# A change to a kernel

A Trainium2 kernel in Tile for eight cores. Each change is traced through the code before it is run; then its result is given, and at the end why.

## The inputs

From the reference program:

~~~python
kernel_name = 'mk_prb_d1_jaxref_r4_8826d1'
_drawn_inputs = setup_float32
def setup_float32(seed: int=0):
    np.random.seed(seed)
    _w = jnp.asarray
    def _L0_attn_setup():
        import jax, jax.numpy as jnp
        import numpy as np
        DT_RANK = 64
        D_STATE = 16
        DIM_INNER = 256
        IN_FEATURES = 256
        def _combine(c1, c2):
            a1, b1 = c1
            a2, b2 = c2
            return (a1 * a2, a2 * b1 + b2)
        key = jax.random.key(0)
        ks = jax.random.split(key, 4)
        B, L = (4, 512)
        x = jax.random.normal(ks[0], (B, L, IN_FEATURES), dtype=jnp.float32)
        W_deltaBC = jax.random.normal(ks[1], (DT_RANK + 2 * D_STATE, IN_FEATURES), dtype=jnp.float32) / np.sqrt(IN_FEATURES)
        W_dt = jax.random.normal(ks[2], (DIM_INNER, DT_RANK), dtype=jnp.float32) / np.sqrt(DT_RANK)
        b_dt = jax.random.normal(ks[3], (DIM_INNER,), dtype=jnp.float32) * 0.01
        A_log = jnp.log(jnp.tile(jnp.arange(1, D_STATE + 1, dtype=jnp.float32), (DIM_INNER, 1)))
        D_param = jnp.ones((DIM_INNER,), dtype=jnp.float32)
        return {'x': x, 'W_deltaBC': W_deltaBC, 'W_dt': W_dt, 'b_dt': b_dt, 'A_log': A_log, 'D_param': D_param}
    _L0_attn_in = _L0_attn_setup()
    def _L0_ffn_setup():
        import jax, jax.numpy as jnp
        import numpy as np
        B, S, H, E, K, F = (4, 512, 256, 8, 128, 1024)
        key = jax.random.key(0)
        k0, k1, k2, k3 = jax.random.split(key, 4)
        sc = lambda d: 1.0 / np.sqrt(d).astype(np.float32)
        return {'x': jax.random.normal(k0, (B, S, H), jnp.float32), 'Wg': jax.random.normal(k1, (E, H), jnp.float32) * sc(H), 'W1': jax.random.normal(k2, (E, H, F), jnp.float32) * sc(H), 'b1': jnp.zeros((E, F), jnp.float32), 'W2': jax.random.normal(k3, (E, F, H), jnp.float32) * sc(F), 'b2': jnp.zeros((E, H), jnp.float32)}
    _L0_ffn_in = _L0_ffn_setup()
    _d = {'L0_attn_x': _L0_attn_in['x'], 'L0_attn_W_deltaBC': _L0_attn_in['W_deltaBC'], 'L0_attn_W_dt': _L0_attn_in['W_dt'], 'L0_attn_b_dt': _L0_attn_in['b_dt'], 'L0_attn_A_log': _L0_attn_in['A_log'], 'L0_attn_D_param': _L0_attn_in['D_param'], 'L0_ffn_Wg': _L0_ffn_in['Wg'], 'L0_ffn_W1': _L0_ffn_in['W1'], 'L0_ffn_b1': _L0_ffn_in['b1'], 'L0_ffn_W2': _L0_ffn_in['W2'], 'L0_ffn_b2': _L0_ffn_in['b2']}
    _x0 = _d['L0_attn_x']
    _d['L0_attn_x'] = jax.random.normal(jax.random.fold_in(jax.random.key(0), 1), (32, 512, 256), dtype=_x0.dtype)
    del _x0
    return _d
def setup_float32(seed=0):
    import zlib
    import numpy as np
    out = dict(_drawn_inputs(seed))
    spreads = {'L0_attn_D_param': (1.0, 0.2), 'L0_ffn_b1': (0.0, 0.8), 'L0_ffn_b2': (0.0, 0.764)}
    factors = {'L0_attn_b_dt': 8.0}
    for name, (base, spread) in spreads.items():
        noise = np.random.default_rng([zlib.crc32(name.encode()), seed]).standard_normal(out[name].shape)
        drawn = base * np.exp(spread * noise) if base else spread * noise
        out[name] = jnp.asarray(drawn.astype(out[name].dtype))
    for name, factor in factors.items():
        out[name] = (out[name] * factor).astype(out[name].dtype)
    return out
def setup_inputs():
    return {k: jnp.asarray(v).astype(jnp.bfloat16) for k, v in setup_float32(0).items()}
~~~

## The kernel

This version passes the check below.

~~~python
import concourse.bass as bass
import concourse.tile as tile
from concourse import mybir
from contextlib import ExitStack
dt = mybir.dt
bf = dt.bfloat16
f32 = dt.float32
u32 = dt.uint32
ALU = mybir.AluOpType
AF = mybir.ActivationFunctionType
ET = mybir.EngineType
NB, L, H = 4, 512, 256
E, KS, F = 8, 128, 1024
NS = 16
NT = NB * L // 128
EPS = 1e-5
LOOK = 12
def input_shard_spec():
    return {"L0_attn_x": (("core_a", "core_b", "hbm"), None, None)}
def kernel(tc, ins, outs):
    nc = tc.nc
    V, S, G, T, D = nc.vector, nc.scalar, nc.gpsimd, nc.tensor, nc.sync
    x_in = ins["L0_attn_x"]
    out = outs[0]
    with ExitStack() as st:
        cp = st.enter_context(tc.tile_pool(name="const", bufs=1))
        rp = st.enter_context(tc.tile_pool(name="rot", bufs=3))
        dp = st.enter_context(tc.tile_pool(name="dr", bufs=1, space=bass.MemoryType.DRAM))
        pb = st.enter_context(tc.tile_pool(name="pb", bufs=3, space=bass.MemoryType.PSUM))
        py = st.enter_context(tc.tile_pool(name="py", bufs=2, space=bass.MemoryType.PSUM))
        pf = st.enter_context(tc.tile_pool(name="pf", bufs=3, space=bass.MemoryType.PSUM))
        def pft(shape, dtype):
            return pf.tile(shape, dtype, name="pf", tag="pf")
        xt = cp.tile([128, NT, H], bf, name="xt")
        for b in range(NB):
            D.dma_start(out=xt[:, b * 4:(b + 1) * 4, :], in_=x_in[b].rearrange("(j p) h -> p j h", p=128))
        wn = cp.tile([96, H], bf, name="wn")
        S.dma_start(out=wn[:], in_=ins["L0_attn_W_deltaBC"][:, :])
        wg = cp.tile([8, H], bf, name="wg")
        S.dma_start(out=wg[:], in_=ins["L0_ffn_Wg"][:, :])
        wdt = cp.tile([128, 2, 64], bf, name="wdt")
        S.dma_start(out=wdt[:], in_=ins["L0_attn_W_dt"][:, :].rearrange("(t p) r -> p t r", p=128))
        vec = cp.tile([68, 128], bf, name="vec")
        S.dma_start(out=vec[0:2, :], in_=ins["L0_attn_b_dt"][:].rearrange("(t p) -> t p", p=128))
        S.dma_start(out=vec[2:4, :], in_=ins["L0_attn_D_param"][:].rearrange("(t p) -> t p", p=128))
        S.dma_start(out=vec[4:68, :], in_=ins["L0_ffn_b1"][:, :].rearrange("e (t p) -> (e t) p", p=128))
        alog = cp.tile([128, 2, NS], bf, name="alog")
        S.dma_start(out=alog[:], in_=ins["L0_attn_A_log"][:, :].rearrange("(t p) s -> p t s", p=128))
        b2r = cp.tile([1, E, H], bf, name="b2r")
        S.dma_start(out=b2r[:], in_=ins["L0_ffn_b2"][:, :].unsqueeze(0))
        ones = cp.tile([128, 128], bf, name="ones")
        V.memset(ones[:], 1.0)
        idb = cp.tile([128, 128], bf, name="idb")
        G.affine_select(out=idb[:], in_=ones[:], pattern=[[-1, 128]], compare_op=ALU.is_equal, fill=0.0, base=0, channel_multiplier=1)
        idf = cp.tile([128, 128], f32, name="idf")
        V.tensor_copy(out=idf[:], in_=idb[:])
        boff = cp.tile([128, NB, E], f32, name="boff")
        G.iota(boff[:], pattern=[[L, NB], [0, E]], base=0, channel_multiplier=0, allow_small_or_imprecise_dtypes=True)
        mhalf = cp.tile([128, 4], f32, name="mhalf")
        V.memset(mhalf[:], -0.5)
        wT = cp.tile([128, 2, 96], bf, name="wT")
        wdT = cp.tile([64, 2, 128], bf, name="wdT")
        wgT = cp.tile([128, 2, 8], bf, name="wgT")
        vecT = cp.tile([128, 68], f32, name="vecT")
        ps = pft([128, 1024], bf)
        for h in range(2):
            T.transpose(ps[:, h * 96:(h + 1) * 96], wn[:, h * 128:(h + 1) * 128], idb[0:96, 0:96])
            T.transpose(ps[0:64, 256 + h * 128:256 + (h + 1) * 128], wdt[:, h, :], idb[:])
            T.transpose(ps[:, 512 + h * 8:512 + (h + 1) * 8], wg[:, h * 128:(h + 1) * 128], idb[0:8, 0:8])
        T.transpose(ps[:, 640:708], vec[:], idb[0:68, 0:68])
        V.tensor_copy(out=wgT[:], in_=ps[:, 512:528].rearrange("p (t c) -> p t c", t=2))
        V.tensor_copy(out=wT[:], in_=ps[:, 0:192].rearrange("p (t c) -> p t c", t=2))
        V.tensor_copy(out=wdT[:], in_=ps[0:64, 256:512].rearrange("p (t c) -> p t c", t=2))
        V.tensor_copy(out=vecT[:], in_=ps[:, 640:708])
        wTd = cp.tile([128, 2, 80], bf, name="wTd")
        V.tensor_copy(out=wTd[:, :, 0:64], in_=wT[:, :, 0:64])
        V.tensor_copy(out=wTd[:, :, 64:80], in_=wT[:, :, 80:96])
        A = cp.tile([128, 2, NS], f32, name="A")
        S.activation(out=A[:], in_=alog[:], func=AF.Exp)
        V.tensor_scalar(out=A[:], in0=A[:], scalar1=-1.0, scalar2=None, op0=ALU.mult)
        dD = cp.tile([128, 2, 128], bf, name="dD")
        for t in range(2):
            V.tensor_scalar(out=dD[:, t, :], in0=idb[:], scalar1=vecT[:, 2 + t:3 + t], scalar2=None, op0=ALU.mult)
        swg = cp.tile([128, 8], f32, name="swg")
        ps = pft([128, 512], f32)
        for h in range(2):
            T.matmul(ps[:, 0:8], lhsT=ones[:], rhs=wgT[:, h, :], start=h == 0, stop=h == 1)
        V.tensor_copy(out=swg[:], in_=ps[:, 0:8])
        st6 = cp.tile([128, NT, 6], f32, name="st6")
        mv = cp.tile([128, NT, 2], f32, name="mv")
        rstd = cp.tile([128, NT], f32, name="rstd")
        xn = cp.tile([128, NT, H], bf, name="xn")
        xT = cp.tile([128, 2, NB * L], bf, name="xT", tag="tmp")
        xnT = cp.tile([128, 2, NB * L], bf, name="xnT")
        lg = cp.tile([128, NT, 8], f32, name="lg")
        xnd = dp.tile([NB * L, H], bf, name="xnd")
        yacc = [dp.tile([L, H], f32, name="yacc%d" % b) for b in range(NB)]
        for b in range(NB):
            for h in range(2):
                p2 = pft([128, 512], bf)
                for j in range(4):
                    T.transpose(p2[:, j * 128:(j + 1) * 128], xt[:, b * 4 + j, h * 128:(h + 1) * 128], idb[:])
                S.copy(out=xT[:, h, b * L:(b + 1) * L], in_=p2[:])
            for t in range(b * 4, b * 4 + 4):
                V.bn_stats(out=st6[:, t, :], in_=xt[:, t, :])
                V.bn_aggr(out=mv[:, t, :], in_=st6[:, t, :])
            sl = slice(b * 4, b * 4 + 4)
            V.tensor_scalar(out=rstd[:, sl], in0=mv[:, sl, 1], scalar1=EPS, scalar2=None, op0=ALU.add)
            G.tensor_tensor(out=rstd[:, sl], in0=rstd[:, sl], in1=mhalf[:], op=ALU.pow)
            for t in range(b * 4, b * 4 + 4):
                V.tensor_scalar(out=xn[:, t, :], in0=xt[:, t, :], scalar1=mv[:, t, 0:1], scalar2=rstd[:, t:t + 1], op0=ALU.subtract, op1=ALU.mult)
        p2 = pft([128, 512], f32)
        for t in range(NT):
            for h in range(2):
                T.matmul(p2[:, t * 8:(t + 1) * 8], lhsT=xT[:, h, t * 128:(t + 1) * 128], rhs=wgT[:, h, :], start=h == 0, stop=h == 1)
        tmp = cp.tile([128, NT, 8], f32, name="tmp1")
        mxe = cp.tile([128, NT], f32, name="mxe")
        V.tensor_tensor(out=tmp[:], in0=mv[:, :, 0:1].to_broadcast([128, NT, 8]), in1=swg[:].unsqueeze(1).to_broadcast([128, NT, 8]), op=ALU.mult)
        V.tensor_tensor(out=lg[:], in0=p2[:, 0:NT * 8].rearrange("p (t s) -> p t s", t=NT), in1=tmp[:], op=ALU.subtract)
        V.tensor_tensor(out=lg[:], in0=lg[:], in1=rstd[:].unsqueeze(2).to_broadcast([128, NT, 8]), op=ALU.mult)
        V.tensor_reduce(out=mxe[:], in_=lg[:], axis=mybir.AxisListType.X, op=ALU.max)
        V.tensor_tensor(out=lg[:], in0=lg[:], in1=mxe[:].unsqueeze(2).to_broadcast([128, NT, 8]), op=ALU.subtract)
        S.activation(out=lg[:], in_=lg[:], func=AF.Exp)
        V.tensor_reduce(out=mxe[:], in_=lg[:], axis=mybir.AxisListType.X, op=ALU.add)
        V.reciprocal(out=mxe[:], in_=mxe[:])
        gt = cp.tile([128, 4, NB, 8], f32, name="gt")
        V.tensor_tensor(out=gt[:].rearrange("p j b e -> p b j e"), in0=lg[:].rearrange("p (b j) e -> p b j e", b=NB),
                        in1=mxe[:].rearrange("p (b j) -> p b j", b=NB).unsqueeze(3).to_broadcast([128, NB, 4, 8]), op=ALU.mult)
        gw = cp.tile([32, L], f32, name="gw")
        p1 = pft([128, 512], f32)
        for j in range(4):
            T.transpose(p1[0:32, j * 128:(j + 1) * 128], gt[:, j, :, :].rearrange("p b e -> p (b e)"), idf[:])
        V.tensor_copy(out=gw[:], in_=p1[0:32, :])
        gsort = cp.tile([32, KS], f32, name="gsort")
        isort = cp.tile([32, KS], u32, name="isort")
        for r in range(16):
            c = slice(r * 8, r * 8 + 8)
            V.max(out=gsort[:, c], in_=gw[:])
            V.max_index(out=isort[:, c], in_max=gsort[:, c], in_values=gw[:])
            if r < 15:
                V.match_replace(out=gw[:], in_to_replace=gsort[:, c], in_values=gw[:], imm_value=-1.0)
        isf = cp.tile([32, KS], f32, name="isf")
        V.tensor_copy(out=isf[:], in_=isort[:])
        p1 = pft([128, 512], f32)
        T.transpose(p1[:, 0:32], isf[:], idf[0:32, 0:32])
        T.transpose(p1[:, 32:64], gsort[:], idf[0:32, 0:32])
        idl = cp.tile([128, 32], u32, name="idl")
        idg = cp.tile([128, 32], u32, name="idg")
        gs = cp.tile([128, 32], f32, name="gs")
        V.tensor_copy(out=idl[:], in_=p1[:, 0:32])
        V.tensor_tensor(out=idg[:], in0=p1[:, 0:32], in1=boff[:].rearrange("p b e -> p (b e)"), op=ALU.add)
        V.tensor_copy(out=gs[:], in_=p1[:, 32:64])
        dlc = cp.tile([80, NB * L], bf, name="dlc")
        Bt = cp.tile([128, NT, NS], f32, name="Bt")
        cdr = dp.tile([16, NB * L], bf, name="cdr")
        delta = cp.tile([128, 2, NB * L], bf, name="delta")
        dx = cp.tile([128, 2, NB * L], bf, name="dx", tag="tmp")
        dxT = cp.tile([128, NT, H], bf, name="dxT")
        with tc.high_priority():
            for b in range(NB):
                sl = slice(b * L, (b + 1) * L)
                for h in range(2):
                    p1 = pft([128, 512], bf)
                    for j in range(4):
                        T.transpose(p1[:, j * 128:(j + 1) * 128], xn[:, b * 4 + j, h * 128:(h + 1) * 128], idb[:])
                    S.copy(out=xnT[:, h, sl], in_=p1[:])
                p1 = pft([128, 512], f32)
                for h in range(2):
                    T.matmul(p1[0:80, :], lhsT=wTd[:, h, :], rhs=xnT[:, h, sl], start=h == 0, stop=h == 1)
                V.tensor_copy(out=dlc[:, sl], in_=p1[0:80, :])
                D.dma_start(out=cdr[:, sl], in_=dlc[64:80, sl])
                for t in range(2):
                    p1 = pft([128, 512], f32)
                    T.matmul(p1[:], lhsT=wdT[:, t, :], rhs=dlc[0:64, sl], start=True, stop=True)
                    S.activation(out=delta[:, t, sl], in_=p1[:], func=AF.Softplus, bias=vecT[:, t:t + 1])
                p1 = pft([128, 512], f32)
                for j in range(4):
                    for h in range(2):
                        T.matmul(p1[:, j * NS:(j + 1) * NS], lhsT=xnT[:, h, b * L + j * 128:b * L + (j + 1) * 128], rhs=wT[:, h, 64:80], start=h == 0, stop=h == 1)
                V.tensor_copy(out=Bt[:, b * 4:b * 4 + 4, :], in_=p1[:, 0:4 * NS].rearrange("p (t s) -> p t s", t=4))
                V.tensor_tensor(out=dx[:, :, sl], in0=delta[:, :, sl], in1=xnT[:, :, sl], op=ALU.mult)
                for t in range(2):
                    p1 = pft([128, 512], bf)
                    for j in range(4):
                        T.transpose(p1[:, j * 128:(j + 1) * 128], dx[:, t, b * L + j * 128:b * L + (j + 1) * 128], idb[:])
                    S.copy(out=dxT[:, b * 4:(b + 1) * 4, t * 128:(t + 1) * 128], in_=p1[:].rearrange("p (j c) -> p j c", j=4))
        for b in range(NB):
            D.dma_start(out=xnd[b * L:(b + 1) * L, :].rearrange("(j p) h -> p j h", p=128), in_=xn[:, b * 4:b * 4 + 4, :])
            G.dma_start(out=yacc[b][:, :].rearrange("(j p) h -> p j h", p=128), in_=xt[:, b * 4:b * 4 + 4, :])
        rows, exT, hT, wts = {}, {}, {}, {}
        def x_load(e):
            w = rp.tile([128, 4096], bf, name="w", tag="w", bufs=3)
            w1 = w[:, 0:2048].rearrange("p (t f) -> p t f", t=2)
            w2 = w[:, 2048:4096].rearrange("p (t f) -> p t f", t=8)
            D.dma_start(out=w1, in_=ins["L0_ffn_W1"][e].rearrange("(t p) f -> p t f", p=128))
            D.dma_start(out=w2, in_=ins["L0_ffn_W2"][e].rearrange("(t p) f -> p t f", p=128))
            wts[e] = (w1, w2)
            r = rp.tile([128, NB, H], bf, name="rows", tag="rows", bufs=2)
            for b in range(NB):
                G.indirect_dma_start(out=r[:, b, :], out_offset=None, in_=xnd[:, :], in_offset=bass.IndirectOffsetOnAxis(ap=idg[:, b * 8 + e:b * 8 + e + 1], axis=0))
            rows[e] = r
        def x_tr(e):
            p1 = pft([128, 1024], bf)
            for h in range(2):
                for b in range(NB):
                    T.transpose(p1[:, (h * 4 + b) * 128:(h * 4 + b + 1) * 128], rows[e][:, b, h * 128:(h + 1) * 128], idb[:])
            x = rp.tile([128, 1024], bf, name="exT", tag="exT", bufs=2)
            S.copy(out=x[:], in_=p1[:])
            exT[e] = x
        def x_l1(e):
            w1 = wts[e][0]
            hT[e] = []
            for f in range(8):
                p1 = pft([128, 512], f32)
                for h in range(2):
                    T.matmul(p1[:], lhsT=w1[:, h, f * 128:(f + 1) * 128], rhs=exT[e][:, h * 512:(h + 1) * 512], start=h == 0, stop=h == 1)
                ht = rp.tile([128, 512], bf, name="ht", tag="ht", bufs=10)
                S.activation(out=ht[:], in_=p1[:], func=AF.Gelu_apprx_tanh, bias=vecT[:, 4 + e * 8 + f:5 + e * 8 + f])
                hT[e].append(ht)
        def x_l2(e):
            w2 = wts[e][1]
            o = rp.tile([128, NB, H], bf, name="oE", tag="oE", bufs=2)
            for bb in range(2):
                p1 = pft([128, 512], f32)
                for b in (bb * 2, bb * 2 + 1):
                    q = p1[:, (b % 2) * H:(b % 2 + 1) * H]
                    for f in range(8):
                        T.matmul(q, lhsT=hT[e][f][:, b * 128:(b + 1) * 128], rhs=w2[:, f, :], start=f == 0, stop=False)
                    T.matmul(q, lhsT=ones[0:1, :], rhs=b2r[0:1, e, :], start=False, stop=True)
                    V.tensor_scalar(out=o[:, b, :], in0=q, scalar1=gs[:, b * 8 + e:b * 8 + e + 1], scalar2=None, op0=ALU.mult)
                    G.indirect_dma_start(out=yacc[b][:, :], out_offset=bass.IndirectOffsetOnAxis(ap=idl[:, b * 8 + e:b * 8 + e + 1], axis=0), in_=o[:, b, :], in_offset=None, compute_op=ALU.add)
        units = []
        for b in range(NB - 1):
            for q in range(4):
                for t in range(2):
                    for s in range(q * 4, q * 4 + 4):
                        units.append((b, q, t, s))
        for t in range(2):
            for s in range(NS):
                units.append((NB - 1, s // 4, t, s))
        cbt, dgt, yp, yss, mine = {}, {}, {}, {}, {}
        def prep(b, q):
            if b >= NB or (b, q) in cbt:
                return
            c = rp.tile([128, 4, L], bf, name="cb", tag="cb", bufs=5)
            D.dma_start(out=c[:], in_=cdr[q * 4:q * 4 + 4, b * L:(b + 1) * L].partition_broadcast(128))
            cbt[b, q] = c
            g = rp.tile([128, 4, 4, 128], bf, name="dg", tag="dg", bufs=5)
            for j in range(4):
                G.affine_select(out=g[:, j], in_=Bt[:, b * 4 + j, q * 4:q * 4 + 4].unsqueeze(2).to_broadcast([128, 4, 128]), pattern=[[0, 4], [-1, 128]], compare_op=ALU.is_equal, fill=0.0, base=0, channel_multiplier=1)
            dgt[b, q] = g
        def unit(i):
            b, q, t, s = units[i]
            prep(b, q)
            a = rp.tile([128, L], bf, name="a", tag="a", bufs=LOOK)
            S.activation(out=a[:], in_=delta[:, t, b * L:(b + 1) * L], func=AF.Exp, scale=A[:, t, s:s + 1])
            with tc.high_priority():
                if (b, t) not in yp:
                    y = py.tile([128, 512], f32, name="yp", tag="yp")
                    yp[b, t] = y
                    for j in range(4):
                        T.matmul(y[:, j * 128:(j + 1) * 128], lhsT=xnT[:, t, b * L + j * 128:b * L + (j + 1) * 128], rhs=dD[:, t, :], start=j == 0, stop=False)
                y = yp[b, t]
                bp = pb.tile([128, 512], f32, name="bp", tag="bp")
                for j in range(4):
                    T.matmul(bp[:, j * 128:(j + 1) * 128], lhsT=dxT[:, b * 4 + j, t * 128:(t + 1) * 128], rhs=dgt[b, q][:, j, s % 4, :], start=True, stop=True)
                h = rp.tile([128, L], bf, name="h", tag="h", bufs=4)
                V.tensor_tensor_scan(out=h[:], data0=a[:], data1=bp[:], initial=0.0, op0=ALU.mult, op1=ALU.add)
                hc = rp.tile([128, L], bf, name="hc", tag="hc", bufs=4)
                eng = V if i % 8 == 7 or i >= 126 else G
                eng.tensor_tensor(out=hc[:], in0=h[:], in1=cbt[b, q][:, s % 4, :], op=ALU.mult)
                for j in range(4):
                    T.matmul(y[:, j * 128:(j + 1) * 128], lhsT=hc[:, j * 128:(j + 1) * 128], rhs=idb[:], start=False, stop=s == NS - 1 and j == 3)
        ya = {}
        def yload(b):
            y = rp.tile([128, 4, H], bf, name="ya", tag="ya", bufs=2)
            G.dma_start(out=y[:], in_=yacc[b][:, :].rearrange("(j p) h -> p j h", p=128))
            ya[b] = y
        def send(b, m, w, cols):
            rv = dp.tile([8, 128, 4 * w], bf, name="rv%d_%d" % (b, cols))
            with tc.collective(replica_groups=[list(range(8))], shared_outs=[rv[:]], sems=1) as cc:
                (recv,) = cc.sems
                inc = cc.remote_dma_broadcast_einops(rv[:], m, remote_sem=recv, repeat="R p f -> S R p f")
                cc.wait_inc(recv, inc, acquire=[rv[:]])
            ov = out[:, :, :].rearrange("(r b) (j p) h -> b r p j h", r=8, p=128)
            for r in range(8):
                D.dma_start(out=ov[b, r, :, :, cols:cols + w], in_=rv[r].rearrange("p (j c) -> p j c", j=4))
        def y_evac(b, t):
            if b not in yss:
                yss[b] = cp.tile([128, 4, H], bf, name="yss%d" % b)
            S.copy(out=yss[b][:, :, t * 128:(t + 1) * 128], in_=yp[b, t][:].rearrange("p (j c) -> p j c", j=4))
        def finish(b):
            yload(b)
            m = rp.tile([128, 4, H], bf, name="mine", tag="mine", bufs=2)
            V.tensor_tensor(out=m[:], in0=yss[b][:], in1=ya[b][:], op=ALU.add)
            send(b, m[:].rearrange("p j h -> p (j h)"), H, 0)
        def finish_half(b, t):
            if b not in ya:
                yload(b)
            m = rp.tile([128, 4, 128], bf, name="mineh", tag="mineh", bufs=2)
            V.tensor_tensor(out=m[:], in0=yp[b, t][:].rearrange("p (j c) -> p j c", j=4), in1=ya[b][:, :, t * 128:(t + 1) * 128], op=ALU.add)
            send(b, m[:].rearrange("p j h -> p (j h)"), 128, t * 128)
        sched = {}
        def at(i, f, *a):
            sched.setdefault(i, []).append((f, a))
        STEP, P0 = 12, 6
        for e in range(E):
            p = P0 + STEP * e
            at(max(0, p - 8), x_load, e)
            at(p - 2, x_tr, e)
            at(p, x_l1, e)
            at(p + 2, x_l2, e)
        for b in range(NB - 1):
            for t in range(2):
                last = max(i for i, u in enumerate(units) if u[0] == b and u[2] == t)
                at(last + LOOK + 2, y_evac, b, t)
        end = P0 + STEP * (E - 1) + 8
        for b in range(NB - 1):
            at(max(end + b * 3, b * 32 + 31 + LOOK + 3), finish, b)
        at(112 + 10, finish_half, NB - 1, 0)
        at(128, finish_half, NB - 1, 1)
        with tc.manual_schedule(engines={ET.Activation}):
            for i in range(130):
                for f, a in sched.pop(i, []):
                    f(*a)
                if i < 128:
                    unit(i)
        assert not sched, sched
~~~

## The check

Each version is built for the chip and then run in the instruction-level simulator with its race detector on. The run must end, and the outputs must be finite and agree with the reference within bounds. A version can fail by a data race, a semaphore race, a deadlock, NaN or inf, wrong values, a read of memory that it has not written, or a refusal by the build. The simulator fills memory that was never written with NaN and refuses most reads of bytes that still belong to an earlier tile. Tile gives a tile its slot at its first write; tiles of one tag take their slots in the order in which the code first writes them, while other ready work may be reordered; a deadlock over slots is found when the kernel is built.

## Change 1, to the kernel above

~~~diff
--- before.py
+++ after.py
@@ -56,6 +56,13 @@
         V.tensor_copy(out=idf[:], in_=idb[:])
         boff = cp.tile([128, NB, E], f32, name="boff")
         G.iota(boff[:], pattern=[[L, NB], [0, E]], base=0, channel_multiplier=0, allow_small_or_imprecise_dtypes=True)
+        rev = cp.tile([128, 128], f32, name="rev")
+        G.memset(rev[:], 1.0)
+        G.affine_select(out=rev[:], in_=rev[:], pattern=[[1, 128]], compare_op=ALU.is_equal, fill=0.0, base=-127, channel_multiplier=1)
+        iotf = cp.tile([128, L], f32, name="iotf", tag="w0")
+        G.iota(iotf[:], pattern=[[1, L]], base=0, channel_multiplier=0, allow_small_or_imprecise_dtypes=True)
+        ioth = cp.tile([128, L], dt.float16, name="ioth")
+        G.tensor_copy(out=ioth[:], in_=iotf[:])
         mhalf = cp.tile([128, 4], f32, name="mhalf")
         V.memset(mhalf[:], -0.5)
         wT = cp.tile([128, 2, 96], bf, name="wT")
@@ -94,7 +101,6 @@
         xnT = cp.tile([128, 2, NB * L], bf, name="xnT")
         lg = cp.tile([128, NT, 8], f32, name="lg")
         xnd = dp.tile([NB * L, H], bf, name="xnd")
-        yacc = [dp.tile([L, H], f32, name="yacc%d" % b) for b in range(NB)]
         for b in range(NB):
             for h in range(2):
                 p2 = pft([128, 512], bf)
@@ -123,40 +129,23 @@
         S.activation(out=lg[:], in_=lg[:], func=AF.Exp)
         V.tensor_reduce(out=mxe[:], in_=lg[:], axis=mybir.AxisListType.X, op=ALU.add)
         V.reciprocal(out=mxe[:], in_=mxe[:])
-        gt = cp.tile([128, 4, NB, 8], f32, name="gt")
-        V.tensor_tensor(out=gt[:].rearrange("p j b e -> p b j e"), in0=lg[:].rearrange("p (b j) e -> p b j e", b=NB),
-                        in1=mxe[:].rearrange("p (b j) -> p b j", b=NB).unsqueeze(3).to_broadcast([128, NB, 4, 8]), op=ALU.mult)
-        gw = cp.tile([32, L], f32, name="gw")
+        gt = cp.tile([128, 2, 2, NB, 8], f32, name="gt")
+        lv = lg[:].rearrange("p (b g j) e -> p j b g e", b=NB, g=2)
+        mx = mxe[:].rearrange("p (b g j) -> p j b g", b=NB, g=2)
+        for j in range(2):
+            V.tensor_tensor(out=gt[:, j].rearrange("p g b e -> p b g e"), in0=lv[:, j], in1=mx[:, j].unsqueeze(3).to_broadcast([128, NB, 2, 8]), op=ALU.mult)
+        gw = [cp.tile([64, 256], f32, name="gw%d" % k) for k in range(2)]
         p1 = pft([128, 512], f32)
-        for j in range(4):
-            T.transpose(p1[0:32, j * 128:(j + 1) * 128], gt[:, j, :, :].rearrange("p b e -> p (b e)"), idf[:])
-        V.tensor_copy(out=gw[:], in_=p1[0:32, :])
-        gsort = cp.tile([32, KS], f32, name="gsort")
-        isort = cp.tile([32, KS], u32, name="isort")
-        for r in range(16):
-            c = slice(r * 8, r * 8 + 8)
-            V.max(out=gsort[:, c], in_=gw[:])
-            V.max_index(out=isort[:, c], in_max=gsort[:, c], in_values=gw[:])
-            if r < 15:
-                V.match_replace(out=gw[:], in_to_replace=gsort[:, c], in_values=gw[:], imm_value=-1.0)
-        isf = cp.tile([32, KS], f32, name="isf")
-        V.tensor_copy(out=isf[:], in_=isort[:])
-        p1 = pft([128, 512], f32)
-        T.transpose(p1[:, 0:32], isf[:], idf[0:32, 0:32])
-        T.transpose(p1[:, 32:64], gsort[:], idf[0:32, 0:32])
-        idl = cp.tile([128, 32], u32, name="idl")
-        idg = cp.tile([128, 32], u32, name="idg")
-        gs = cp.tile([128, 32], f32, name="gs")
-        V.tensor_copy(out=idl[:], in_=p1[:, 0:32])
-        V.tensor_tensor(out=idg[:], in0=p1[:, 0:32], in1=boff[:].rearrange("p b e -> p (b e)"), op=ALU.add)
-        V.tensor_copy(out=gs[:], in_=p1[:, 32:64])
+        for j in range(2):
+            T.transpose(p1[0:64, j * 128:(j + 1) * 128], gt[:, j].rearrange("p g b e -> p (g b e)"), idf[:])
+        V.tensor_copy(out=gw[0][:], in_=p1[0:64, 0:256])
         dlc = cp.tile([80, NB * L], bf, name="dlc")
         Bt = cp.tile([128, NT, NS], f32, name="Bt")
         cdr = dp.tile([16, NB * L], bf, name="cdr")
         delta = cp.tile([128, 2, NB * L], bf, name="delta")
         dx = cp.tile([128, 2, NB * L], bf, name="dx", tag="tmp")
         dxT = cp.tile([128, NT, H], bf, name="dxT")
-        with tc.high_priority():
+        if True:
             for b in range(NB):
                 sl = slice(b * L, (b + 1) * L)
                 for h in range(2):
@@ -186,14 +175,40 @@
                     S.copy(out=dxT[:, b * 4:(b + 1) * 4, t * 128:(t + 1) * 128], in_=p1[:].rearrange("p (j c) -> p j c", j=4))
         for b in range(NB):
             D.dma_start(out=xnd[b * L:(b + 1) * L, :].rearrange("(j p) h -> p j h", p=128), in_=xn[:, b * 4:b * 4 + 4, :])
-            G.dma_start(out=yacc[b][:, :].rearrange("(j p) h -> p j h", p=128), in_=xt[:, b * 4:b * 4 + 4, :])
+        gi = cp.tile([64, 2, KS], f32, name="gi")
+        isort = cp.tile([64, KS], u32, name="isort")
+        for r in range(16):
+            c = slice(r * 8, r * 8 + 8)
+            V.max(out=gi[:, 0, c], in_=gw[r % 2][:])
+            if r < 15:
+                V.match_replace(out=gw[1 - r % 2][:], in_to_replace=gi[:, 0, c], in_values=gw[r % 2][:], imm_value=-1.0)
+            V.max_index(out=isort[:, c], in_max=gi[:, 0, c], in_values=gw[r % 2][:])
+        last_topk = V.tensor_copy(out=gi[:, 1, :], in_=isort[:])
+        sT = cp.tile([128, 2, 64], f32, name="sT")
+        p1 = pft([128, 512], f32)
+        for k in range(2):
+            T.transpose(p1[:, k * 64:(k + 1) * 64], gi[:, k, :], idf[0:64, 0:64])
+        V.tensor_copy(out=sT[:], in_=p1[:, 0:128].rearrange("p (k c) -> p k c", k=2))
+        p2 = pft([128, 512], f32)
+        T.matmul(p2[:, 0:64].rearrange("p (k c) -> p k c", k=2), lhsT=rev[:], rhs=sT[:, :, 32:64], start=True, stop=True)
+        gs = cp.tile([128, 32], f32, name="gs")
+        first = cp.tile([128, 32], f32, name="first")
+        idf_l = cp.tile([128, 32], f32, name="idf_l")
+        idg = cp.tile([128, 32], u32, name="idg")
+        V.tensor_tensor(out=first[:], in0=sT[:, 0, 0:32], in1=p2[:, 0:32], op=ALU.is_ge)
+        V.tensor_tensor(out=gs[:], in0=sT[:, 0, 0:32], in1=p2[:, 0:32], op=ALU.max)
+        V.tensor_scalar(out=idf_l[:], in0=p2[:, 32:64], scalar1=256.0, scalar2=None, op0=ALU.add)
+        V.tensor_tensor(out=sT[:, 1, 0:32], in0=sT[:, 1, 0:32], in1=idf_l[:], op=ALU.subtract)
+        V.tensor_tensor(out=sT[:, 1, 0:32], in0=sT[:, 1, 0:32], in1=first[:], op=ALU.mult)
+        V.tensor_tensor(out=idf_l[:], in0=idf_l[:], in1=sT[:, 1, 0:32], op=ALU.add)
+        V.tensor_tensor(out=idg[:], in0=idf_l[:], in1=boff[:].rearrange("p b e -> p (b e)"), op=ALU.add)
         rows, exT, hT, wts = {}, {}, {}, {}
         def x_load(e):
-            w = rp.tile([128, 4096], bf, name="w", tag="w", bufs=3)
+            w = rp.tile([128, 4096], bf, name="w", tag="w", bufs=4)
             w1 = w[:, 0:2048].rearrange("p (t f) -> p t f", t=2)
             w2 = w[:, 2048:4096].rearrange("p (t f) -> p t f", t=8)
-            D.dma_start(out=w1, in_=ins["L0_ffn_W1"][e].rearrange("(t p) f -> p t f", p=128))
-            D.dma_start(out=w2, in_=ins["L0_ffn_W2"][e].rearrange("(t p) f -> p t f", p=128))
+            S.dma_start(out=w1, in_=ins["L0_ffn_W1"][e].rearrange("(t p) f -> p t f", p=128))
+            S.dma_start(out=w2, in_=ins["L0_ffn_W2"][e].rearrange("(t p) f -> p t f", p=128))
             wts[e] = (w1, w2)
             r = rp.tile([128, NB, H], bf, name="rows", tag="rows", bufs=2)
             for b in range(NB):
@@ -217,9 +232,9 @@
                 ht = rp.tile([128, 512], bf, name="ht", tag="ht", bufs=10)
                 S.activation(out=ht[:], in_=p1[:], func=AF.Gelu_apprx_tanh, bias=vecT[:, 4 + e * 8 + f:5 + e * 8 + f])
                 hT[e].append(ht)
+        oE = cp.tile([128, E, NB, H], bf, name="oE")
         def x_l2(e):
             w2 = wts[e][1]
-            o = rp.tile([128, NB, H], bf, name="oE", tag="oE", bufs=2)
             for bb in range(2):
                 p1 = pft([128, 512], f32)
                 for b in (bb * 2, bb * 2 + 1):
@@ -227,8 +242,7 @@
                     for f in range(8):
                         T.matmul(q, lhsT=hT[e][f][:, b * 128:(b + 1) * 128], rhs=w2[:, f, :], start=f == 0, stop=False)
                     T.matmul(q, lhsT=ones[0:1, :], rhs=b2r[0:1, e, :], start=False, stop=True)
-                    V.tensor_scalar(out=o[:, b, :], in0=q, scalar1=gs[:, b * 8 + e:b * 8 + e + 1], scalar2=None, op0=ALU.mult)
-                    G.indirect_dma_start(out=yacc[b][:, :], out_offset=bass.IndirectOffsetOnAxis(ap=idl[:, b * 8 + e:b * 8 + e + 1], axis=0), in_=o[:, b, :], in_offset=None, compute_op=ALU.add)
+                S.copy(out=oE[:, e, bb * 2:bb * 2 + 2, :], in_=p1[:].rearrange("p (b h) -> p b h", b=2))
         units = []
         for b in range(NB - 1):
             for q in range(4):
@@ -245,10 +259,11 @@
             c = rp.tile([128, 4, L], bf, name="cb", tag="cb", bufs=5)
             D.dma_start(out=c[:], in_=cdr[q * 4:q * 4 + 4, b * L:(b + 1) * L].partition_broadcast(128))
             cbt[b, q] = c
-            g = rp.tile([128, 4, 4, 128], bf, name="dg", tag="dg", bufs=5)
-            for j in range(4):
-                G.affine_select(out=g[:, j], in_=Bt[:, b * 4 + j, q * 4:q * 4 + 4].unsqueeze(2).to_broadcast([128, 4, 128]), pattern=[[0, 4], [-1, 128]], compare_op=ALU.is_equal, fill=0.0, base=0, channel_multiplier=1)
-            dgt[b, q] = g
+            if q % 2 == 0:
+                g = rp.tile([128, 4, 8, 128], bf, name="dg", tag="dg", bufs=3)
+                for j in range(4):
+                    G.affine_select(out=g[:, j], in_=Bt[:, b * 4 + j, q * 4:q * 4 + 8].unsqueeze(2).to_broadcast([128, 8, 128]), pattern=[[0, 8], [-1, 128]], compare_op=ALU.is_equal, fill=0.0, base=0, channel_multiplier=1)
+                dgt[b, q] = dgt[b, q + 1] = g
         def unit(i):
             b, q, t, s = units[i]
             prep(b, q)
@@ -258,24 +273,27 @@
                 if (b, t) not in yp:
                     y = py.tile([128, 512], f32, name="yp", tag="yp")
                     yp[b, t] = y
+                    T.matmul(y[:].rearrange("p (j c) -> p j c", j=4), lhsT=idb[:], rhs=xt[:, b * 4:b * 4 + 4, t * 128:(t + 1) * 128], start=True, stop=False)
                     for j in range(4):
-                        T.matmul(y[:, j * 128:(j + 1) * 128], lhsT=xnT[:, t, b * L + j * 128:b * L + (j + 1) * 128], rhs=dD[:, t, :], start=j == 0, stop=False)
+                        T.matmul(y[:, j * 128:(j + 1) * 128], lhsT=xnT[:, t, b * L + j * 128:b * L + (j + 1) * 128], rhs=dD[:, t, :], start=False, stop=False)
                 y = yp[b, t]
                 bp = pb.tile([128, 512], f32, name="bp", tag="bp")
                 for j in range(4):
-                    T.matmul(bp[:, j * 128:(j + 1) * 128], lhsT=dxT[:, b * 4 + j, t * 128:(t + 1) * 128], rhs=dgt[b, q][:, j, s % 4, :], start=True, stop=True)
+                    T.matmul(bp[:, j * 128:(j + 1) * 128], lhsT=dxT[:, b * 4 + j, t * 128:(t + 1) * 128], rhs=dgt[b, q][:, j, s % 8, :], start=True, stop=True)
                 h = rp.tile([128, L], bf, name="h", tag="h", bufs=4)
-                V.tensor_tensor_scan(out=h[:], data0=a[:], data1=bp[:], initial=0.0, op0=ALU.mult, op1=ALU.add)
+                scan = V.tensor_tensor_scan(out=h[:], data0=a[:], data1=bp[:], initial=0.0, op0=ALU.mult, op1=ALU.add)
                 hc = rp.tile([128, L], bf, name="hc", tag="hc", bufs=4)
                 eng = V if i % 8 == 7 or i >= 126 else G
                 eng.tensor_tensor(out=hc[:], in0=h[:], in1=cbt[b, q][:, s % 4, :], op=ALU.mult)
                 for j in range(4):
                     T.matmul(y[:, j * 128:(j + 1) * 128], lhsT=hc[:, j * 128:(j + 1) * 128], rhs=idb[:], start=False, stop=s == NS - 1 and j == 3)
-        ya = {}
-        def yload(b):
-            y = rp.tile([128, 4, H], bf, name="ya", tag="ya", bufs=2)
-            G.dma_start(out=y[:], in_=yacc[b][:, :].rearrange("(j p) h -> p j h", p=128))
-            ya[b] = y
+        PTs = {}
+        def build_pt(b):
+            PT = rp.tile([128, E, L], bf, name="PT", tag="w", bufs=4)
+            for e in range(E):
+                k = b * 8 + e
+                V.tensor_scalar(out=PT[:, e, :], in0=ioth[:], scalar1=idf_l[:, k:k + 1], scalar2=gs[:, k:k + 1], op0=ALU.is_equal, op1=ALU.mult)
+            PTs[b] = PT
         def send(b, m, w, cols):
             rv = dp.tile([8, 128, 4 * w], bf, name="rv%d_%d" % (b, cols))
             with tc.collective(replica_groups=[list(range(8))], shared_outs=[rv[:]], sems=1) as cc:
@@ -290,15 +308,22 @@
                 yss[b] = cp.tile([128, 4, H], bf, name="yss%d" % b)
             S.copy(out=yss[b][:, :, t * 128:(t + 1) * 128], in_=yp[b, t][:].rearrange("p (j c) -> p j c", j=4))
         def finish(b):
-            yload(b)
             m = rp.tile([128, 4, H], bf, name="mine", tag="mine", bufs=2)
-            V.tensor_tensor(out=m[:], in0=yss[b][:], in1=ya[b][:], op=ALU.add)
+            for q in range(2):
+                p1 = pft([128, 512], f32)
+                T.matmul(p1[:], lhsT=idb[:], rhs=yss[b][:, q * 2:q * 2 + 2, :].rearrange("p j h -> p (j h)"), start=True, stop=False)
+                for j in range(2):
+                    for e in range(E):
+                        T.matmul(p1[:, j * H:(j + 1) * H], lhsT=PTs[b][:, e, (q * 2 + j) * 128:(q * 2 + j + 1) * 128], rhs=oE[:, e, b, :], start=False, stop=e == E - 1 and j == 1)
+                S.copy(out=m[:, q * 2:q * 2 + 2, :], in_=p1[:].rearrange("p (j h) -> p j h", j=2))
             send(b, m[:].rearrange("p j h -> p (j h)"), H, 0)
+        def scatter_half(b, t):
+            for j in range(4):
+                for e in range(E):
+                    T.matmul(yp[b, t][:, j * 128:(j + 1) * 128], lhsT=PTs[b][:, e, j * 128:(j + 1) * 128], rhs=oE[:, e, b, t * 128:(t + 1) * 128], start=False, stop=False)
         def finish_half(b, t):
-            if b not in ya:
-                yload(b)
             m = rp.tile([128, 4, 128], bf, name="mineh", tag="mineh", bufs=2)
-            V.tensor_tensor(out=m[:], in0=yp[b, t][:].rearrange("p (j c) -> p j c", j=4), in1=ya[b][:, :, t * 128:(t + 1) * 128], op=ALU.add)
+            S.copy(out=m[:], in_=yp[b, t][:].rearrange("p (j c) -> p j c", j=4))
             send(b, m[:].rearrange("p j h -> p (j h)"), 128, t * 128)
         sched = {}
         def at(i, f, *a):
@@ -316,13 +341,21 @@
                 at(last + LOOK + 2, y_evac, b, t)
         end = P0 + STEP * (E - 1) + 8
         for b in range(NB - 1):
+            at(max(end + b * 3, b * 32 + 31 + LOOK + 3), build_pt, b)
             at(max(end + b * 3, b * 32 + 31 + LOOK + 3), finish, b)
-        at(112 + 10, finish_half, NB - 1, 0)
+        at(104, build_pt, NB - 1)
+        at(108, scatter_half, NB - 1, 0)
+        at(120, scatter_half, NB - 1, 1)
+        at(112 + LOOK, finish_half, NB - 1, 0)
         at(128, finish_half, NB - 1, 1)
         with tc.manual_schedule(engines={ET.Activation}):
             for i in range(130):
                 for f, a in sched.pop(i, []):
                     f(*a)
                 if i < 128:
-                    unit(i)
+                    if i < 16:
+                        with tc.issue_after(last_topk.ins):
+                            unit(i)
+                    else:
+                        unit(i)
         assert not sched, sched
~~~

### Trace

1. Hunks, in order.
 - New const tiles: `rev` (f32, 128 wide), `iotf` (f32, 512, own tag "w0"), `ioth` (float16, 512).
 - `yacc` and its DMAs go, and with them the accumulating scatter and `yload`.
 - Top-k works on `[64, 256]` halves held in `gw[0]`/`gw[1]`, with `gi`, `isort`, `sT`, and a merge through PSUM `p2` into `gs`, `idf_l`, `idg`.
 - `tc.high_priority()` becomes `if True:`, and top-k moves after that block.
 - Tag "w" goes from 3 to 4 buffers, with its DMAs on `S`; `oE` moves from two rotating slots to const `[128, E, NB, H]`.
 - Tag "dg" has 3 buffers of twice the size, indexed `s % 8`.
 - `yp` opens with a matmul of `xt`.
 - `PT` tiles share tag "w"; `finish`, `scatter_half` and `finish_half` use PE and ACT. Schedule entries change, and units 0 to 15 sit in `issue_after(last_topk.ins)`.

2. Top-k halves. The view `(b g j)` gives t = 4b + 2g + j, so partition g\*32 + b\*8 + e holds local index j\*128 + p of token half g. `gt[:, j]` rearranged, `lv[:, j]` and the broadcast `mx[:, j]` are all [128, 4, 2, 8]. `gw[0]` is filled from `p1[0:64, 0:256]`.
 Is `gw[1]` read before it is written? At r=0 max reads `gw[0]` and `match_replace` writes `gw[1]`; r=1 reads `gw[1]` and overwrites `gw[0]` after r=0's `max_index` in code order; r=15 reads `gw[1]`, written at r=14. Each buffer has its writer, and Tile's tracking supplies the waits.

3. Merge. `rev[p, i]` is 1 only at p + i = 127, so the matmul yields sorted half 1 reversed. Taking the larger of a[i] and b[127-i] selects the top 128 of two descending lists. Index: `idf_l` = idx1 + 256, then plus (idx0 - that)\*`first`, integers below 512 and exact in fp32. Each tensor_tensor here has at most one PSUM input, as the Trainium skill's PSUM page demands. The order of slots changes but the set does not. Values follow.

4. Scatter as matmul. `PT[:, e, l]` is `gs` where l equals the local index, else 0; float16 holds 0 to 511 exactly, and both pointer scalars are f32. PT's token slice transposed times `oE[:, e, b, :]` gives [tokens, 256], gated once, since `x_l2` no longer multiplies by `gs`. `oE` is written by `S.copy` for both b of a bank. In `x_l2` the second group's start clears bits over the first group's columns, but not their data, and the first group is already finished. The copy reads 512 written columns.

5. `yp`. The new first matmul writes all 512 columns with start=True, and later ones use start=False, so all add. `xt[:, b*4:b*4+4, t*128:...]` is [128, 4, 128], matching y, and it carries the residual that `yacc` held. Unit 96 opens yp(3,0), before `scatter_half` at 108; unit 112 opens yp(3,1), before 120. The stops come at units 111 and 127, after the scatters in code. `finish` likewise starts on the full bank with `yss`, then adds.

6. Slots of tag "w". Loads come at 0, 10, 22, ... 82; `build_pt` at 98 (b=0), 101 (b=1), 104 (b=3), 110 (b=2). Is there a cycle? PT0 replaces w4, PT1 w5, PT3 w6, PT2 w7; the last reader of w7 is `x_l2(7)` at 92. All four PT tiles fit at once. ACT waits at most on PE work fed by earlier ACT entries: `y_evac(2,1)` at 109 precedes `finish(2)` at 110. `finish_half(3,0)` at 124 needs unit 111, whose `a` is already issued. No cycle appears.

7. `issue_after`. The V instructions of units 0 to 15 queue behind the index copy. That copy depends on `gw`, not on any unit, so nothing closes a loop. `dg`: three buffers; `dgt[b, q+1]` is set together with the even q, and `units` meets q=0 before q=1, so the key exists. For q=1, `s % 8` runs 4 to 7, matching columns q\*4 to q\*4+7 of the even block.

8. Space. PSUM still is 3 + 2 + 3 = 8 banks. SBUF growth is large, so the bytes per partition are summed.
 - Const, 8192 each: `xt`, `xn`, tag "tmp", `xnT`, `delta`, `dxT` = 49152.
 - Const, others: `oE` 8\*4\*256\*2 = 16384; `yss` 3\*2048 = 6144; `b2r` 4096; `dlc` 4096; `Bt` 1024; `rev` 512, `iotf` 2048, `ioth` 1024; `gw` 2048; `gi` 1024; `isort` 512; `sT` 512; `gs`, `first`, `idf_l`, `idg` 512. Sum 39936.
 - Small const: `wn`, `wg`, `wdt`, `vec`, `alog`, `ones`, `idb`, `idf`, `boff`, `mhalf`, `wT`, `wdT`, `wgT`, `vecT`, `wTd`, `A`, `dD`, `swg`, `st6`, `mv`, `rstd`, `lg`, `tmp1`, `mxe`, `gt` come to about 7168.
 - Const total about 96256.
 - Rot: w 4\*8192 = 32768; rows 4096; exT 4096; ht 10240; cb 20480; dg 3\*8192 = 24576; a 12288; h 4096; hc 4096; mine 4096; mineh 2048. Sum 122880.
 Total about 219136 bytes, 214 KiB.

9. Does this fit? The Trainium skill's SBUF page gives 224 KiB active per partition on trn2, less 16 KiB of DMA-descriptor scratch: about 208 KiB, 212992 bytes. The excess is about 6 KiB. Could tiles share? Tag "w0" has no other member, so `iotf` saves nothing; only "tmp" and "w" are shared, and both are counted once. Fewer partitions save nothing, since a tile's bytes are reserved on all 128.
 The passing version serves as a comparison: removing `oE`, `rev`, `iotf`, `ioth`, one w buffer and the larger dg, and restoring the rotating oE (4096), ya (4096) and the old top-k tiles, gives about 194432, well inside. The growth of about 24700 bytes carries the sum across.

10. Weighing. Values, PSUM groups and slot order all close. The one place that does not is the SBUF total, about 6 KiB over the usable space, on every schedule and before anything runs. The forecast is that the build finds no room for the pools. The remaining doubt is whether the full 16 KiB of scratch is held back; if it were not, the riskiest new access would be PT in tag "w", closed by `x_l2(7)` at 92 before 98.

Verdict before the run: the build refuses it (chance of passing: 17 in 100).

### Result

The version was refused by the build.

~~~text
ValueError: Not enough space for pool "rot" with 120 kb per partition, max_allocated=0 in MemoryType.SB. There was 113.84375 kb per partition left
Pool allocated at kernel.py:33
~~~

## Trying a fix

Step 9 found this: pool "rot" wants 120 kb, step 8's 122880 bytes, and 113.84375 kb was left. A repair must free 6.15625 kb; tag "dg", at three slots of 8 kb, needs only the two that block 3 keeps live.

~~~diff
--- before.py
+++ after.py
@@ -261,5 +261,5 @@
             cbt[b, q] = c
             if q % 2 == 0:
-                g = rp.tile([128, 4, 8, 128], bf, name="dg", tag="dg", bufs=3)
+                g = rp.tile([128, 4, 8, 128], bf, name="dg", tag="dg", bufs=2)
                 for j in range(4):
                     G.affine_select(out=g[:, j], in_=Bt[:, b * 4 + j, q * 4:q * 4 + 8].unsqueeze(2).to_broadcast([128, 8, 128]), pattern=[[0, 8], [-1, 128]], compare_op=ALU.is_equal, fill=0.0, base=0, channel_multiplier=1)
~~~

Pool "rot" falls to 112 kb, leaving 1.84375 kb. Block 3 holds exactly two dg tiles. Its first reuses the slot last read by unit 79, its second the slot last read by unit 95, so neither waits on a later unit. PSUM is unchanged. The remaining risk is a fault in the new merge, scatter or shared tag "w" that the space refusal hid; steps 2 to 7 found none. Chance of passing: 80 in 100.

The patched version passed the check.

The run confirms that one slot less for "dg" frees enough space and that this version hid no second fault that the check finds; it was not run on a chip. The patch cures the fault. It gives up the third "dg" slot, hence room to build a tile further ahead. A slot taken from "w", in both places where that tag is made, would free the same 8192 bytes.

## Why change 1 failed

The rule is that the pools together must fit the usable bytes of a partition. The Trainium skill's SBUF page gives about 208 KiB, and the build applies it before anything runs. Before the change about 24704 bytes fewer were in use: `oE` and `ya` rotated in two slots each, "w" had three, and five "dg" slots were half as large.

On a chip. The build refuses this version, so no program exists and nothing reaches a chip.

The trace in hindsight. Steps 8 and 9 decided it, and reached the real cause. The sum for "rot" is exact. The const total of 96256 is 160 below 212992 − 116576 = 96416; the printed tiles, padded to 32 bytes, do sum to 96256, and nothing printed accounts for the other 160. By the message the excess was 6304 bytes, against the 6144 implied. The closing doubt about the 16 KiB of scratch is settled: the figures fit 208 KiB, not 224.

Step 6 is false in "ACT waits at most on PE work fed by earlier ACT entries": `S.activation(out=a[:]` of unit i also waits for the slot that V's `tensor_tensor_scan` of unit i − 12 releases. That does not make a cycle, and the patched version keeps it. The trace named no second fault, and the passing run showed none.

To carry over. When a change turns rotating tiles into const ones and adds a buffer to a shared tag, sum both pools in bytes per partition against about 208 KiB, counting each tag once at its largest tile times its buffers.
